# A change to a kernel

A Trainium2 kernel in Tile for eight cores. Each change is traced through the code before it is run; then its result is given, and at the end why.

## The inputs

From the reference program:

~~~python
kernel_name = 'mk_adj_ffn_d1_adj_r2_994187'
~~~

The reference program's inputs, by name, type and shape, before any split over the cores:

~~~text
x: bfloat16 [8192, 128]
adj: bfloat16 [8192, 8192]
L0_gnn_W: bfloat16 [128, 128]
L0_ffn_ln1_w: bfloat16 [128]
L0_ffn_ln2_w: bfloat16 [128]
L0_ffn_wq: bfloat16 [128, 128]
L0_ffn_wk: bfloat16 [64, 128]
L0_ffn_wv: bfloat16 [64, 128]
L0_ffn_wo: bfloat16 [128, 128]
L0_ffn_router_w: bfloat16 [8, 128]
L0_ffn_w1: bfloat16 [8, 341, 128]
L0_ffn_w2: bfloat16 [8, 128, 341]
L0_ffn_w3: bfloat16 [8, 341, 128]
~~~

## The kernel

This version passes the check below. Parts that the changes do not touch are left out, as marked.

~~~python
from contextlib import ExitStack
import ml_dtypes
import numpy as np
import concourse.bass as bass
from concourse import mybir
F32 = mybir.dt.float32
F16 = mybir.dt.float16
BF16 = mybir.dt.bfloat16
F8 = mybir.dt.float8e4
ACTF = mybir.ActivationFunctionType
ALU = mybir.AluOpType
AXX = mybir.AxisListType.X
NT, NC, NB = 8192, 8, 8
HID, NE = 341, 8
HF = HID * NE
NK = 22
PAIRS = [(t, e) for e in range(NE) for t in range(NK) if max(128 * t, HID * e) < min(128 * t + 128, HID * e + HID)]
NP = len(PAIRS)
N_AT = 16
def input_shard_spec():
    return {}
def _tables():
# ... lines 23 to 26 left out
    for c in range(NC):
        for j, f in enumerate((np.cos, np.sin)):
            rope[c, :, :, j] = np.tile(f(emb[c::8]).T, (4, 1)).reshape(128, NB, 128)
# ... lines 30 to 47 left out
    cst[:, NP + 1] = 1.0 - 2.0 * dup
    return rope.reshape(NC, 128, NB * 256), mask.reshape(NC, 128, 256).astype(ml_dtypes.bfloat16), cst, neg
def _gnn_order():
    t_in = [4.3 + 1.59 * (n + 1) for n in range(4 * NB)]
    s_ok = [1e9] * NB
    free, slot, ready, left = list(range(N_AT)), {}, {}, {}
    todo = [(i, b) for i in range(NB) for b in range(NB)]
    order, t, n = [], 4.3, 0
    while n < 4 * NB or todo:
        if n < 4 * NB and t_in[n] <= t and free:
# ... lines 58 to 62 left out
            if q == 3:
                s_ok[i] = t + (7.0 if i < NB - 1 else 4.0)
            order.append(("T", i, q))
            n += 1
            continue
        for i, b in todo:
            if ready.get((i, b // 2), 1e9) <= t and s_ok[b] <= t:
# ... lines 70 to 72 left out
                left[i, b // 2] -= 1
                if not left[i, b // 2]:
                    free.append(slot[i, b // 2])
                break
        else:
            t += 0.05
    return order, slot
def kernel(tc, ins, outs):
    nc = tc.nc
# ... lines 82 to 94 left out
    with es:
        sb = es.enter_context(tc.sbuf_pool(name="sb", bufs=1))
        wk = wk0 = es.enter_context(tc.sbuf_pool(name="wk", bufs=2))
        ps = es.enter_context(tc.psum_pool(name="ps", bufs=1))
        def ps_s(shape, dt=F32, name="s"):
            return ps.tile(shape, dt, name=name, tag="s", bufs=2)
        def ps_m(shape, dt=F32, name="m"):
            return ps.tile(shape, dt, name=name, tag="m", bufs=1)
        x_bf = sb.tile([128, NB, 128], BF16, name="x_bf")
        nc.sync.dma_start(out=x_bf[:], in_=x_src)
        idf = sb.tile([128, 128], F32, name="idf")
        nc.scalar.dma_start(out=idf[:], in_=id_d[:, :])
        wg_n = sb.tile([128, 128], BF16, name="wg_n")
        nc.scalar.dma_start(out=wg_n[:], in_=ins["L0_gnn_W"][:, :])
        cst = sb.tile([128, NP + 2], F32, name="cst")
        nc.scalar.dma_start(out=cst[:], in_=cst_d[:, :])
        wq_n = sb.tile([128, 128], BF16, name="wq_n")
        nc.scalar.dma_start(out=wq_n[:], in_=ins["L0_ffn_wq"][:, :])
        wkv_n = sb.tile([128, 128], BF16, name="wkv_n")
        nc.scalar.dma_start(out=wkv_n[0:64, :], in_=ins["L0_ffn_wk"][:, :])
        nc.scalar.dma_start(out=wkv_n[64:128, :], in_=ins["L0_ffn_wv"][:, :])
        wo_n = sb.tile([128, 128], BF16, name="wo_n")
        nc.scalar.dma_start(out=wo_n[:], in_=ins["L0_ffn_wo"][:, :])
        rw_n = sb.tile([8, 128], BF16, name="rw_n")
        nc.scalar.dma_start(out=rw_n[:], in_=ins["L0_ffn_router_w"][:, :])
        ln_n = sb.tile([128, 2], BF16, name="ln_n")
        nc.scalar.dma_start(out=ln_n[:, 0:1], in_=ins["L0_ffn_ln1_w"].rearrange("(c o) -> c o", o=1))
        nc.scalar.dma_start(out=ln_n[:, 1:2], in_=ins["L0_ffn_ln2_w"].rearrange("(c o) -> c o", o=1))
        mask = sb.tile([128, 8, 32], BF16, name="mask")
        idb = sb.tile([128, 128], BF16, name="idb")
        nc.vector.tensor_copy(idb[:], idf[:])
        idh = sb.tile([128, 128], F16, name="idh")
        nc.vector.tensor_copy(idh[:], idf[:])
        mhalf = sb.tile([128, 8], F32, name="mhalf")
        nc.gpsimd.memset(mhalf[:], -0.5)
        late = {"e": sb.tile([128, 8], F32, name="ebase")}
        nc.gpsimd.memset(late["e"][:], float(np.e))
        def powm(o, i, n):
            nc.gpsimd.tensor_tensor(o, i, mhalf[:, :n], ALU.pow)
        S_all = [sb.tile([128, NC, 128], F16, name=f"S{a}") for a in range(NB)]
        S_own = [sb.tile([128, 128], F16, name=f"So{a}") for a in range(NB)]
        KV = [sb.tile([128, NC, 192], F16, name=f"KV{a}") for a in range(NB)]
        KV_own = [sb.tile([128, 192], F16, name=f"KVo{a}") for a in range(NB)]
        Kp = [sb.tile([128, 8, 128], F16, name=f"Kp{a}") for a in range(NB)]
        QT = sb.tile([128, NB, 2, 128], F16, name="QT")
        V = [sb.tile([128, 8, 2, 33], F16, name=f"V{a}") for a in range(NB)]
        for a in range(NB):
            nc.gpsimd.memset(V[a][:, :, :, 32:33], 1.0)
        dinv = sb.tile([128, NB], F32, name="dinv")
        x1 = [sb.tile([128, 128], F32, name=f"x1_{a}") for a in range(NB)]
        mvx = sb.tile([128, NB, 2], F32, name="mvx")
        rrx = sb.tile([128, NB, 2], F32, name="rrx")
        R_all = [t[:].bitcast(BF16) for t in S_all]
        lsave = sb.tile([128, NB, 4], F32, name="lsave")
        fine = sb.tile([128, NB + 1], F32, name="fine")
        zero = sb.tile([128, 128], F16, name="zero")
        nc.gpsimd.memset(zero[:], 0.0)
        onef = sb.tile([128, 128], F32, name="onef")
        nc.gpsimd.memset(onef[:], 1.0)
        flag_own = sb.tile([128, 4], F32, name="flag_own")
        flag_all = sb.tile([128, NC, 4], F32, name="flag_all")
        diagP = []
        for t in range(4):
            P = sb.tile([128, 2, 2, 2, 128], BF16, name=f"dP{t}")
# ... lines 159 to 163 left out
        def allgather(dst, src, slot):
            inc = cc.remote_dma_broadcast_einops(dst, src, remote_sem=cc.sems[slot], repeat="R p f -> S p R f")
            cc.wait_inc(cc.sems[slot], inc, acquire=[dst])
        acc = [ps.tile([128, 4, 128], F32, name=f"acc{i}", tag=f"acc{i}", bufs=1) for i in range(2)]
        acc_started = [False, False]
        def acc_mm(i, lhsT, rhs):
            t = acc[i % 2]
            nc.tensor.matmul(t[:, i // 2, :], lhsT, rhs, start=not acc_started[i % 2], stop=True, skip_group_check=True)
            acc_started[i % 2] = True
        gnn = ExitStack()
        anp = gnn.enter_context(tc.sbuf_pool(name="anp", bufs=3))
        atp = gnn.enter_context(tc.sbuf_pool(name="atp", bufs=1))
        s32 = atp.tile([128, NB, 128], F32, name="s32")
        AT_slots = [atp.tile([128, 2, NC, 128], BF16, name=f"at{i}") for i in range(N_AT)]
        order, slot = _gnn_order()
        WgT = sb.tile([128, 128], BF16, name="WgT")
# ... lines 180 to 182 left out
        mv0 = sb.tile([128, NB, 2], F32, name="mv0")
        for a in range(NB):
            st = wk.tile([128, 6], F32, name="st")
            nc.vector.bn_stats(st[:], x_bf[:, a, :])
            nc.vector.bn_aggr(mv0[:, a, :], st[:])
        ve0 = sb.tile([128, NB], F32, name="ve0")
        nc.vector.tensor_scalar(ve0[:], mv0[:, :, 1], 1e-5, None, ALU.add)
        r0 = sb.tile([128, NB], F32, name="r0")
        powm(r0[:], ve0[:], NB)
        def support(a):
            ln = wk.tile([128, 128], F16, name="ln")
            nc.vector.tensor_scalar(ln[:], x_bf[:, a, :], mv0[:, a, 0:1], r0[:, a : a + 1], ALU.subtract, ALU.mult)
            yield "m"
            pt = ps_m([128, 128], F16)
            nc.tensor.transpose(pt[:], ln[:], idh[:])
            lnT = wk.tile([128, 128], F16, name="lnT")
            nc.vector.tensor_copy(lnT[:], pt[:])
            yield "m"
            pp = ps_m([128, 128])
            nc.tensor.matmul(pp[:], lnT[:], WgT[:], start=True, stop=True)
            nc.vector.tensor_copy(s32[:, a, :], pp[:])
        rs = {}
        def transposes(a, q):
            if q == 0:
                rs[a] = wk.tile([128, 4], F32, name="rs")
            An = anp.tile([128, 2048], BF16, name="An")
            nc.sync.dma_start(out=An[:], in_=a_src[:, a].rearrange("o p j -> (o p) j")[:, q * 2048 : q * 2048 + 2048])
            if q < 3:
                junk = wk.tile([128, 2048], BF16, name="junk", bufs=1)
                nc.scalar.activation(junk[:], An[:], ACTF.Copy, accum_out=rs[a][:, q : q + 1])
            else:
                junk = wk.tile([128, 1024], BF16, name="junk8", bufs=1)
                nc.vector.scalar_tensor_tensor(junk[:], An[:, 0:1024], 1.0, An[:, 1024:2048], ALU.mult, ALU.add, accum_out=rs[a][:, q : q + 1])
            pt = ps_s([128, 2, NC, 128], BF16)
            Av = An[:].rearrange("p (b l c) -> p b c l", b=2, c=NC)
            for b2 in range(2):
# ... lines 219 to 222 left out
        def degrees(a):
            r3 = wk.tile([128, 1], F32, name="r3")
            nc.vector.tensor_reduce(r3[:], rs[a][:], AXX, ALU.add)
            deg = wk.tile([128, 1], F32, name="deg")
            nc.vector.tensor_scalar(deg[:], r3[:], 1.0, None, ALU.add)
            powm(dinv[:, a : a + 1], deg[:], 1)
        def send_support(a):
            nc.vector.tensor_scalar(S_own[a][:], s32[:, a, :], dinv[:, a : a + 1], None, ALU.mult)
            allgather(S_all[a][:], S_own[a][:], a)
        def product(i, b):
            if b == i:
                acc_mm(i, idh[:], S_own[i][:])
            at = AT_slots[slot[i, b // 2]]
            for c in range(NC):
                acc_mm(i, at[:, b % 2, c, :], S_all[b][:, c, :])
        lnw = sb.tile([128, 2], F32, name="lnw")
        Wn = sb.tile([128, 3, 128], BF16, name="Wn")
        Wr = sb.tile([128, 3, 128], BF16, name="Wr")
        WvT = sb.tile([128, 64], BF16, name="WvT")
        WoT = sb.tile([128, 128], BF16, name="WoT")
        RwT = sb.tile([128, 8], F32, name="RwT")
        def att_weights():
            nc.sync.dma_start(out=mask[:], in_=mask_d[:, :, :][bass.ds(pid, 1)].rearrange("o p l -> (o p) l"))
            nc.vector.tensor_copy(lnw[:], ln_n[:])
            def rot_weights(m, src):
                for u in range(2):
                    wn = Wn[:, m, :].rearrange("c (g u f d) -> c g u f d", g=2, u=2, f=2)[:, :, u]
                    wr = Wr[:, m, :].rearrange("c (g u f d) -> c g u f d", g=2, u=2, f=2)[:, :, u]
                    nc.vector.tensor_copy(wn, src)
                    nc.vector.tensor_scalar(wr[:, :, 0, :], src[:, :, 1, :], -1.0, None, ALU.mult)
                    nc.vector.tensor_copy(wr[:, :, 1, :], src[:, :, 0, :])
# ... lines 254 to 256 left out
            qn = wk.tile([128, 128], BF16, name="qn", bufs=1)
# ... lines 258 to 265 left out
            qn = wk.tile([128, 128], BF16, name="qn", bufs=1)
# ... lines 267 to 279 left out
        def bank(shape, dt=F32):
            spare["n"] += 1
            tag = spare["tags"][spare["n"] % len(spare["tags"])]
            return ps.tile(shape, dt, name="bk", tag=tag, bufs=1)
        def head(a):
            t1 = wk.tile([128, 128], F32, name="t1", bufs=1)
            nc.scalar.activation(t1[:], acc[a % 2][:, a // 2, :], ACTF.Relu, scale=dinv[:, a : a + 1])
            nc.vector.tensor_tensor(x1[a][:], t1[:], x_bf[:, a, :], ALU.add)
            st = wk.tile([128, 6], F32, name="st")
            nc.vector.bn_stats(st[:], x1[a][:])
            nc.vector.bn_aggr(mvx[:, a, :], st[:])
            v2 = wk.tile([128, 2], F32, name="v2")
            nc.gpsimd.tensor_scalar(v2[:, 0:1], mvx[:, a, 1:2], 1.0 + 1e-6, 1e-11, ALU.mult, ALU.add)
            nc.gpsimd.tensor_scalar(v2[:, 1:2], mvx[:, a, 1:2], 1e-5, None, ALU.add)
            powm(rrx[:, a, :], v2[:], 2)
        def tail(a):
            first = a == 0
            early = "twk" not in late
            wk = wk0 if early else late["twk"]
            rp = wk.tile([128, 2, 128], F32, name="rp", bufs=2 if early else 3)
            nc.sync.dma_start(out=rp[:].rearrange("p t l -> p (t l)"), in_=rope_src[:, a])
            hn = wk.tile([128, 128], F32, name="hn", bufs=2 if early else 3)
# ... lines 302 to 305 left out
            hT = wk.tile([128, 2, 128], BF16, name="hT", bufs=2 if early else 3)
            nc.scalar.activation(hT[:, 0, :], pt[:], ACTF.Copy, scale=lnw[:, 0:1])
            nc.vector.scalar_tensor_tensor(hT[:, 1, :], pt[:], lnw[:, 0:1], hT[:, 0, :], ALU.mult, ALU.subtract)
            yield "m"
            pn = ps_s([128, 512])[:] if first else bank([128, 512])[:]
            pn = pn[:, 0:384].rearrange("p (m l) -> p m l", m=3)
            for m in (2, 0, 1):
                for u in range(2):
                    nc.tensor.matmul(pn[:, m, :], Wn[:, m, :], hT[:, u, :], start=(u == 0), stop=(u == 1))
            ta = wk.tile([128, 3, 128], F32, name="ta", bufs=2 if early else 3)
            cosb = rp[:, 0:1, :]
            if first:
                nc.vector.tensor_tensor(ta[:, 2, :], pn[:, 2, :], rp[:, 0, :], ALU.mult)
            else:
                nc.vector.tensor_tensor(ta[:], pn, cosb.to_broadcast([128, 3, 128]), ALU.mult)
            if not first:
                yield "m"
            pr = ps_s([128, 512])[:] if first else bank([128, 512])[:]
            prv = pr[:, 0:384].rearrange("p (m l) -> p m l", m=3)
            for m in (2, 0, 1):
# ... lines 326 to 330 left out
            tb = wk.tile([128, 3, 128], F32, name="tb", bufs=2 if early else 3)
            nc.vector.tensor_tensor(tb[:, 2, :], prv[:, 2, :], rp[:, 1, :], ALU.mult)
            ks = wk.tile([128, 128], F32, name="ks", bufs=2 if early else 3)
            nc.vector.tensor_tensor(ks[:], ta[:, 2, :], tb[:, 2, :], ALU.add)
            nc.scalar.copy(KV_own[a][:, 128:192], pr[:, 384:448])
            k16 = wk.tile([128, 128], F16, name="k16", bufs=2 if early else 3)
            nc.vector.tensor_scalar(k16[:], ks[:], cst[:, NP + 1 : NP + 2], None, ALU.mult)
            nc.vector.scalar_tensor_tensor(KV_own[a][:, 0:128], ks[:], cst[:, NP : NP + 1], k16[:], ALU.mult, ALU.add)
            allgather(KV[a][:], KV_own[a][:], NB + a)
            if first:
                nc.vector.tensor_tensor(ta[:, 0:2, :], pn[:, 0:2, :], cosb.to_broadcast([128, 2, 128]), ALU.mult)
            nc.vector.tensor_tensor(tb[:, 0:2, :], prv[:, 0:2, :], rp[:, 1:2, :].to_broadcast([128, 2, 128]), ALU.mult)
            nc.vector.tensor_tensor(QT[:, a], ta[:, 0:2, :], tb[:, 0:2, :], ALU.add)
            for _ in range(1 if first else 3):
                yield "w"
            yield "x"
            nc.vector.tensor_copy(Kp[a][:].rearrange("p s (c r) -> p s c r", c=NC), KV[a][:, :, 0:128].rearrange("p c (s r) -> p s c r", r=16))
            vt = wk.tile([128, 4, 128], F16, name="vt", bufs=2 if early else 3)
# ... lines 349 to 351 left out
        def vtail(a):
            vt = vts[a]
            yield "m"
            pv = bank([128, 4, 128], F16)
            for t in range(4):
                nc.tensor.transpose(pv[:, t, :], vt[:, t, :], idh[:])
            for h in range(2):
                (nc.scalar.copy if a < 3 else nc.vector.tensor_copy)(V[a][:, 4 * h : 4 * h + 4, :, 0:32], pv[:, :, 64 * h : 64 * h + 64].rearrange("p t (g d) -> p t g d", g=2))
        def open_pools():
            late["moe"] = es.enter_context(tc.sbuf_pool(name="moe", bufs=1, reuse_waits="tile"))
            late["twk"] = es.enter_context(tc.sbuf_pool(name="twk", bufs=1, reuse_waits="tile"))
            late["mwk"] = es.enter_context(tc.sbuf_pool(name="mwk", bufs=2, reuse_waits="tile"))
        def moe_weights():
            moe, mwk = late["moe"], late["mwk"]
            wn = []
            for n in ("L0_ffn_w1", "L0_ffn_w3"):
                w = moe.tile([128, NK, 128], BF16, name=n[-2:] + "n")
# ... lines 369 to 374 left out
            w2n = moe.tile([128, NK * 128], BF16, name="w2n")
            nc.vector.memset(w2n[:, HF:], 0.0)
            nc.sync.dma_start(out=w2n[:, 0:HF].rearrange("c (e h) -> c e h", e=NE), in_=ins["L0_ffn_w2"][:, :, :].rearrange("e c h -> c e h"))
            late["W1T"] = W1T = moe.tile([128, NK, 128], BF16, name="W1T")
            late["W3T"] = W3T = moe.tile([128, NK, 128], BF16, name="W3T")
            late["W2T"] = W2T = moe.tile([128, NP, 128], BF16, name="W2T")
            late["R_own"] = [moe.tile([128, 128], BF16, name=f"Ro{a}") for a in range(NB)]
# ... lines 382 to 402 left out
        def front(a):
            mwk, yb = late["mwk"], ybs[a]
            pt = ps_m([128, 128], F16)
            nc.tensor.transpose(pt[:], yb[:].rearrange("p h d -> p (h d)"), idh[:])
            yT = mwk.tile([128, 128], F16, name="yT")
            nc.vector.tensor_copy(yT[:], pt[:])
            yr = mwk.tile([128, 128], F32, name="yr")
# ... lines 410 to 413 left out
            xa = mwk.tile([128, 128], F32, name="xa")
            nc.vector.tensor_tensor(xa[:], po[:], yr[:], ALU.add)
            sq = mwk.tile([128, 128], F32, name="sq")
            ss = mwk.tile([128, 1], F32, name="ss")
            nc.vector.scalar_tensor_tensor(sq[:], xa[:], 1.0, xa[:], ALU.mult, ALU.mult, accum_out=ss[:])
            ms = mwk.tile([128, 1], F32, name="ms")
            nc.vector.tensor_scalar(ms[:], ss[:], 1.0 / 128, 1e-6, ALU.mult, ALU.add)
            rf = mwk.tile([128, 1], F32, name="rf")
            powm(rf[:], ms[:], 1)
            yield "w"
            yield "x"
            base = mwk.tile([128, 128], F32, name="base")
            nc.gpsimd.tensor_tensor(base[:], xa[:], x1[a][:], ALU.add)
            fl = mwk.tile([128, 128], F32, name="fl")
            nc.vector.tensor_scalar(fl[:], xa[:], rf[:], None, ALU.mult)
            yield "w"
            yield "m"
            pf = ps_m([128, 128])
            nc.tensor.transpose(pf[:], fl[:], idf[:])
            fTb = mwk.tile([128, 128], F16, name="fTb")
            nc.vector.tensor_scalar(fTb[:], pf[:], lnw[:, 1:2], None, ALU.mult)
            fT = mwk.tile([128, 128], F32, name="fT")
            nc.vector.tensor_scalar(fT[:], pf[:], lnw[:, 1:2], None, ALU.mult)
            yield "w"
            yield "m"
            pr = ps_m([128, 8])
            nc.tensor.matmul(pr[:], fT[:], RwT[:], start=True, stop=True)
            lg = mwk.tile([128, 8], F32, name="lg")
            nc.vector.tensor_copy(lg[:], pr[:])
            m8 = mwk.tile([128, 8], F32, name="m8")
            nc.vector.max(m8[:], lg[:])
            nm = mwk.tile([128, 1], F32, name="nm")
            nc.vector.tensor_scalar(nm[:], m8[:, 0:1], -1.0, None, ALU.mult)
            yield "w"
            yield "x"
            ex = mwk.tile([128, 8], F32, name="ex")
            Z = mwk.tile([128, 1], F32, name="Z")
            nc.scalar.activation(ex[:], lg[:], ACTF.Exp, bias=nm[:], accum_out=Z[:])
            em = mwk.tile([128, 8], F32, name="em")
            s2_ = mwk.tile([128, 1], F32, name="s2_")
            nc.vector.scalar_tensor_tensor(em[:], lg[:], m8[:, 1:2], ex[:], ALU.is_ge, ALU.mult, accum_out=s2_[:])
            den = mwk.tile([128, 1], F32, name="den")
            nc.vector.scalar_tensor_tensor(den[:], Z[:], 1e-9, s2_[:], ALU.mult, ALU.add)
            rd = mwk.tile([128, 1], F32, name="rd")
            nc.vector.reciprocal(rd[:], den[:])
            gt = mwk.tile([128, 8], F32, name="gt")
            nc.vector.tensor_scalar(gt[:], em[:], rd[:], None, ALU.mult)
            fronts[a] = fTb, gt, base
        def experts(a, send=None):
            mwk, W1T, W3T, W2T, R_own = (late[n] for n in ("mwk", "W1T", "W3T", "W2T", "R_own"))
            fTb, gt, base = fronts[a]
            hh = [mwk.tile([128, 2, 128], BF16, name="hh", bufs=NK) for _ in range(NK // 2)]
            def act_part(n, h):
                th = mwk.tile([128, 2, 128], F32, name="th")
                nc.scalar.activation(th[:], h[:, 0:2], ACTF.Tanh, scale=0.5)
                qq = mwk.tile([128, 2, 128], F32, name="qq")
                nc.vector.scalar_tensor_tensor(qq[:], th[:], 1.0, h[:, 0:2], ALU.add, ALU.mult)
                nc.vector.tensor_tensor(hh[n][:], qq[:], h[:, 2:4], ALU.mult)
            for n in range(NK // 2):
                h = ps.tile([128, 4, 128], F32, name="h13", tag=f"acc{n % 2}", bufs=1)
                for j in range(2):
                    nc.tensor.matmul(h[:, j, :], W1T[:, 2 * n + j, :], fTb[:], start=True, stop=True)
                for j in range(2):
                    nc.tensor.matmul(h[:, 2 + j, :], W3T[:, 2 * n + j, :], fTb[:], start=True, stop=True)
                yield "A"
                act_part(n, h)
                yield "B"
            prev = [base, None]
            for half in range(2):
                pm = ps.tile([128, 4, 128], F32, name="pm", tag=f"acc{(half + 1) % 2}", bufs=1)
                for e4 in range(4):
                    mine = [k for k in range(NP) if PAIRS[k][1] == 4 * half + e4]
                    for k in mine:
                        t = PAIRS[k][0]
                        nc.tensor.matmul(pm[:, e4, :], hh[t // 2][:, t % 2, :], W2T[:, k, :], start=(k == mine[0]), stop=(k == mine[-1]))
                    if e4 == 1:
                        yield "B"
                yield "A"
                for e4 in range(4):
                    e = half * 4 + e4
                    if e4 and late.get("fine"):
                        yield "A"
                    nxt = mwk.tile([128, 128], F32, name=f"mo{e % 2}")
                    if prev[e % 2] is None:
                        nc.vector.tensor_scalar(nxt[:], pm[:, e4, :], gt[:, e : e + 1], None, ALU.mult)
                    else:
                        nc.vector.scalar_tensor_tensor(nxt[:], pm[:, e4, :], gt[:, e : e + 1], prev[e % 2][:], ALU.mult, ALU.add)
                    prev[e % 2] = nxt
                if half == 0:
                    yield "B"
            nc.vector.tensor_tensor(R_own[a][:], prev[0][:], prev[1][:], ALU.add)
            dst, slot = send(a) if send else (R_all[a], 2 * NB + a)
            allgather(dst, R_own[a][:], slot)
            nc.sync.dma_start(out=out_v[a], in_=dst)
        def last_tile(a, fill, rest, check):
            mwk, W1T, W3T, W2T, R_own = (late[n] for n in ("mwk", "W1T", "W3T", "W2T", "R_own"))
            yb = ybs[a]
            wm = ps_s([128, 2, 512])
            def warm(n):
                for _ in range(n):
                    nc.tensor.matmul(wm[:, 0, 0:128], idb[:], idb[:], start=True, stop=True)
            pt = ps_m([128, 128], F16)
            nc.tensor.transpose(pt[:], yb[:].rearrange("p h d -> p (h d)"), idh[:])
            for f in rest:
                f()
            next(check)
            fill(1)
            warm(8)
            yT = mwk.tile([128, 128], F16, name="yT")
            nc.vector.tensor_copy(yT[:], pt[:])
            po = ps_m([128, 128])
            nc.tensor.matmul(po[:], yT[:], WoT[:], start=True, stop=True)
            warm(8)
            fill(1)
            xa = mwk.tile([128, 128], F32, name="xa")
            nc.vector.tensor_tensor(xa[:], po[:], late["yr"][:], ALU.add)
            sq = mwk.tile([128, 128], F32, name="sq")
            ss = mwk.tile([128, 1], F32, name="ss")
            nc.vector.scalar_tensor_tensor(sq[:], xa[:], 1.0, xa[:], ALU.mult, ALU.mult, accum_out=ss[:])
            ms = mwk.tile([128, 1], F32, name="ms")
            nc.vector.tensor_scalar(ms[:], ss[:], 1.0 / 128, 1e-6, ALU.mult, ALU.add)
            rf = mwk.tile([128, 1], F32, name="rf")
            powm(rf[:], ms[:], 1)
            fill(2)
            warm(14)
            fl = mwk.tile([128, 128], F32, name="fl")
            nc.vector.tensor_scalar(fl[:], xa[:], rf[:], None, ALU.mult)
            base = mwk.tile([128, 128], F32, name="base")
            nc.gpsimd.tensor_tensor(base[:], xa[:], x1[a][:], ALU.add)
            pf = ps_m([128, 128])
            nc.tensor.transpose(pf[:], fl[:], idf[:])
            fill(2)
            warm(8)
            fTb = mwk.tile([128, 128], F16, name="fTb")
            nc.vector.tensor_scalar(fTb[:], pf[:], lnw[:, 1:2], None, ALU.mult)
            fT = mwk.tile([128, 128], F32, name="fT")
            nc.vector.tensor_scalar(fT[:], pf[:], lnw[:, 1:2], None, ALU.mult)
            def gates():
                pr = ps_m([128, 8])
                nc.tensor.matmul(pr[:], fT[:], RwT[:], start=True, stop=True)
                lg = mwk.tile([128, 8], F32, name="lg")
                nc.vector.tensor_copy(lg[:], pr[:])
                m8 = mwk.tile([128, 8], F32, name="m8")
                nc.vector.max(m8[:], lg[:])
                yield
                df = mwk.tile([128, 8], F32, name="df")
                nc.vector.tensor_scalar(df[:], lg[:], m8[:, 0:1], None, ALU.subtract)
                ex = mwk.tile([128, 8], F32, name="ex")
                nc.gpsimd.tensor_tensor(ex[:], late["e"][:], df[:], ALU.pow)
                yield
                em = mwk.tile([128, 8], F32, name="em")
                s2_ = mwk.tile([128, 1], F32, name="s2_")
                Z = mwk.tile([128, 1], F32, name="Z")
                nc.vector.tensor_reduce(Z[:], ex[:], AXX, ALU.add)
                nc.vector.scalar_tensor_tensor(em[:], lg[:], m8[:, 1:2], ex[:], ALU.is_ge, ALU.mult, accum_out=s2_[:])
                yield
                den = mwk.tile([128, 1], F32, name="den")
                nc.vector.scalar_tensor_tensor(den[:], Z[:], 1e-9, s2_[:], ALU.mult, ALU.add)
                rd = mwk.tile([128, 1], F32, name="rd")
                nc.vector.reciprocal(rd[:], den[:])
                gt = mwk.tile([128, 8], F32, name="gt")
                nc.vector.tensor_scalar(gt[:], em[:], rd[:], None, ALU.mult)
                late["gt"] = gt
            fill(100)
            G = gates()
            hhs = []
            banks = {}
            state = {"k": 0, "prev": base, "mo": 0}
            def bank_of(e):
                b = {0: "acc0", 1: "acc0", 2: "acc1", 3: "acc1", 4: "o", 5: "o", 6: "m", 7: "acc0"}[e]
                if (e, b) not in banks:
                    t = ps.tile([128, 4, 128], F32, name="pm", tag=b, bufs=1)
                    for e2 in range(NE):
                        if {0: 0, 1: 0, 2: 1, 3: 1, 4: 2, 5: 2, 6: 3, 7: 4}[e2] == {0: 0, 1: 0, 2: 1, 3: 1, 4: 2, 5: 2, 6: 3, 7: 4}[e]:
                            banks[e2, {0: "acc0", 1: "acc0", 2: "acc1", 3: "acc1", 4: "o", 5: "o", 6: "m", 7: "acc0"}[e2]] = t
                return banks[e, b][:, e % 2, :]
            def down(avail):
                while state["k"] < NP and PAIRS[state["k"]][0] < avail:
                    t, e = PAIRS[state["k"]]
                    first = state["k"] == 0 or PAIRS[state["k"] - 1][1] != e
                    end = state["k"] == NP - 1 or PAIRS[state["k"] + 1][1] != e
                    if e == 7 and first:
                        gate(1)
                    nc.tensor.matmul(bank_of(e), hhs[t // 4][:, t % 4, :], W2T[:, state["k"], :], start=first, stop=end)
                    state["k"] += 1
            def gate(upto):
                while state["mo"] <= upto:
                    e = state["mo"]
                    nxt = R_own[a] if e == NE - 1 else mwk.tile([128, 128], F32, name=f"mo{e % 2}")
                    nc.vector.scalar_tensor_tensor(nxt[:], bank_of(e), late["gt"][:, e : e + 1], state["prev"][:], ALU.mult, ALU.add)
                    state["prev"] = nxt
                    state["mo"] += 1
            for g, t0 in enumerate(range(0, NK, 4)):
                n = min(4, NK - t0)
                h = ps_s([128, 2, 4, 128], name="hl")
                for u, W in enumerate((W1T, W3T)):
                    for j in range(n):
                        nc.tensor.matmul(h[:, u, j, :], W[:, t0 + j, :], fTb[:], start=True, stop=True)
                if g == 0:
                    next(G)
                    next(check)
                if g >= 2:
                    down(4 * (g - 1))
                sl = wk.tile([128, 2, 2, 2, 128], BF16, name="P", bufs=3)
                sl = sl[:].rearrange("p g s h q -> p (g s h q)").bitcast(F32).rearrange("p (t q) -> p t q", t=4)
                nc.scalar.activation(sl[:, 0:n, :], h[:, 0, 0:n, :], ACTF.Silu)
                hh = diagP[g // 2][:, g % 2].rearrange("p s h q -> p (s h) q")
                nc.vector.scalar_tensor_tensor(hh[:, 0:n, :], sl[:, 0:n, :], 2.0, h[:, 1, 0:n, :], ALU.mult, ALU.mult)
                hhs.append(hh)
                if g < 3:
                    next(G, None)
                if g == 3:
                    next(check, None)
                    gate(1)
                if g == 4:
                    gate(3)
            down(NK)
            gate(NE - 1)
            allgather(R_all[a], R_own[a][:], 2 * NB + a)
            nc.sync.dma_start(out=out_v[a], in_=R_all[a])
        def check_rows():
            lf = lsave[:].rearrange("p a h -> p (a h)")
            lo = wk.tile([128, 4 * NB], F32, name="lo", bufs=1)
            nc.vector.tensor_scalar(lo[:], lf, 1e-30, None, ALU.is_ge)
            hi = wk.tile([128, 4 * NB], F32, name="hi", bufs=1)
            nc.vector.scalar_tensor_tensor(hi[:], lf, 1e36, lo[:], ALU.is_le, ALU.mult, accum_out=fine[:, NB : NB + 1])
            nf = wk.tile([128, 1], F32, name="nf", bufs=1)
            nc.vector.tensor_reduce(nf[:], fine[:], AXX, ALU.add)
            bad = wk.tile([128, 1], F32, name="bad", bufs=1)
            nc.vector.tensor_scalar(bad[:], nf[:], 128.0 * NB + 4 * NB - 0.5, None, ALU.is_lt)
            yield "m"
            pb = ps_m([128, 1])
            nc.tensor.matmul(pb[:], onef[:], bad[:], start=True, stop=True)
            nc.vector.tensor_copy(flag_own[:], pb[:].to_broadcast([128, 4]))
            allgather(flag_all[:], flag_own[:], 3 * NB)
            yield "x"
            fs = wk.tile([1, 1], F32, name="fs", bufs=1)
            nc.vector.tensor_reduce(fs[:], flag_all[0:1, :, 0], AXX, ALU.add)
            late["flag"] = fi = sb.tile([1, 1], mybir.dt.int32, name="fi")
            nc.vector.tensor_copy(fi[:], fs[:])
        def with_maximum():
            flat = [t[:].rearrange("p g s h q -> p (g s h q)") for t in diagP]
            neg = flat[0]
            nc.sync.dma_start(out=neg, in_=neg_d[:, :, :][bass.ds(pid, 1)].rearrange("o p l -> (o p) l"))
            def rows(a, g, h2, kg):
                sc = ps_s([128, 512])
                gs = slice(64 * g, 64 * g + 64)
                nc.tensor.matmul(sc[:], QT[gs, a, h2, :], Kp[kg // 2][gs, 4 * (kg % 2) : 4 * (kg % 2) + 4, :], start=True, stop=True)
                if kg < 2 * a:
                    return sc[:]
                sm = flat[1].bitcast(F32)
                nc.vector.tensor_tensor(sm, sc[:], neg[:, 512 * (kg - 2 * a) : 512 * (kg - 2 * a) + 512], ALU.add)
                return sm
            for a in range(NB):
                n = 2 * a + 2
                gm = wk.tile([128, 4, 16], F32, name="gm", bufs=1)
                for g in range(2):
                    for h2 in range(2):
                        for kg in range(n):
                            nc.vector.tensor_reduce(gm[:, 2 * g + h2, kg : kg + 1], rows(a, g, h2, kg), AXX, ALU.max)
                mx = wk.tile([128, 4], F32, name="mx", bufs=1)
                nc.vector.tensor_reduce(mx[:], gm[:, :, 0:n], AXX, ALU.max)
                nm = wk.tile([128, 4], F32, name="nmx", bufs=1)
                nc.vector.tensor_scalar(nm[:], mx[:], -SC, None, ALU.mult)
                O = ps.tile([128, 4, 33], F32, name="O", tag="o", bufs=1)
                for g in range(2):
                    for h2 in range(2):
                        for kg in range(n):
                            h = 2 * g + h2
                            P = wk.tile([128, 2, 2, 2, 128], BF16, name="P", bufs=3)
                            P = P[:].rearrange("p g s h q -> p (g s h q)")
                            nc.scalar.activation(P[:, 0:512], rows(a, g, h2, kg), ACTF.Exp, scale=SC, bias=nm[:, h : h + 1])
                            pt = ps_m([128, 4, 128], BF16)
                            for t in range(4):
                                nc.tensor.transpose(pt[:, t, :], P[:, 128 * t : 128 * t + 128], idb[:])
                            PT = flat[2 + kg % 2][:, 0:512].rearrange("p (t q) -> p t q", t=4)
                            nc.vector.tensor_copy(PT, pt[:])
                            for t in range(4):
                                nc.tensor.matmul(O[:, h, :], PT[:, t, :], V[kg // 2][:, 4 * (kg % 2) + t, g, :], start=(h == 0 and kg == 0 and t == 0), stop=True, skip_group_check=True)
                rl = wk.tile([128, 4], F32, name="rl")
                nc.vector.reciprocal(rl[:], O[:, :, 32])
                yb = wk.tile([128, 4, 32], F16, name="yb", bufs=NB)
                nc.vector.tensor_tensor(yb[:], O[:, :, 0:32], rl[:].rearrange("p (h o) -> p h o", o=1).to_broadcast([128, 4, 32]), ALU.mult)
                ybs[a] = yb
                for _ in front(a):
                    pass
                again = lambda a: (KV[a][:].rearrange("p c f -> p (c f)")[:, 0:1024].rearrange("p (c f) -> p c f", c=NC).bitcast(BF16), 3 * NB + 1 + a)
                for _ in experts(a, again):
                    pass
        SC = float(32.0**-0.5)
        def scores(a, s0):
            diag = s0 >= 8 * a
            q0 = 16 * (s0 - 8 * a) if diag else 0
            sc = ps_s([128, 2, 2, 2, 128])
            for s2 in range(2):
                s = s0 + s2
                for g in range(2):
                    gs = slice(64 * g, 64 * g + 64)
                    nc.tensor.matmul(sc[:, g, s2, :, q0:], Kp[s // 8][gs, s % 8, :], QT[gs, a, :, q0:], start=True, stop=True)
            P = diagP[q0 // 32] if diag else wk.tile([128, 2, 2, 2, 128], BF16, name="P", bufs=3)
            Pf = P[:].rearrange("p g s h q -> p (g s h) q")
            nc.scalar.activation(Pf[:, :, q0:], sc[:].rearrange("p g s h q -> p (g s h) q")[:, :, q0:], ACTF.Exp, scale=SC)
            return P
        def causal(s0, a, P):
            if s0 >= 8 * a:
                q0 = 16 * (s0 - 8 * a)
                Pf = P[:].rearrange("p g s h q -> p (g s h) q")
                nc.vector.tensor_tensor(Pf[:, :, q0 : q0 + 32], Pf[:, :, q0 : q0 + 32], mask[:], ALU.mult)
        ybs = {}
        cur = {}
        def values(a, s0, P):
            while ("vtail", s0 // 8) not in ended:
                run(("vtail",))
            if s0 == 0:
                cur["O"] = ps.tile([128, 4, 33], F32, name="O", tag="o", bufs=1)
            O = cur["O"]
            for s2 in range(2):
# ... lines 731 to 740 left out
        def normalise(defer=None):
            while finish:
                a, O = finish.pop()
                rl = wk.tile([128, 4], F32, name="rl")
# ... lines 745 to 747 left out
                yb = wk.tile([128, 4, 32], F16, name="yb", bufs=NB)
                nc.vector.tensor_tensor(yb[:], O[:, :, 0:32], rl[:].rearrange("p (h o) -> p h o", o=1).to_broadcast([128, 4, 32]), ALU.mult)
                ybs[a] = yb
                if defer is not None:
                    defer.append(lambda: nc.vector.tensor_copy(lsave[:, a, :], O[:, :, 32]))
                    continue
                ok = wk.tile([128, 128], F16, name="ok", bufs=1)
# ... lines 755 to 758 left out
        def start(kind, i, make):
            if (kind, i) not in started:
                started.add((kind, i))
                gens.append([kind, i, make(), "B" if kind == "experts" else "x"])
        def run(kinds, m=1):
            for it in [it for it in gens if it[0] in kinds]:
                if it[3] == "m":
                    if not m:
                        continue
                    m -= 1
                if it[0] == "experts" and it[3] != m:
                    continue
                try:
                    it[3] = next(it[2])
                except StopIteration:
                    gens.remove(it)
                    ended.add((it[0], it[1]))
            return m
        late_steps = []
        def gnn_step():
            nonlocal pos
            if pos == len(order):
                return False
            k, i, j = order[pos]
            pos += 1
            if k == "P":
                product(i, j)
                left[i] -= 1
                if not left[i]:
                    head(i)
                return True
            transposes(i, j)
            for a in range(NB):
# ... lines 792 to 799 left out
            if j == 3:
                degrees(i)
                if i == NB - 1:
                    send_support(i)
                else:
                    late_steps.append(lambda: send_support(i))
            return True
        def start_tails():
            for a in range(NB):
                n = 3 if "twk" in late else 2
                if not left[a] and (a < n or ("tail", a - n) in ended):
                    start("tail", a, lambda: tail(a))
                if ("tail", a) in ended:
                    start("vtail", a, lambda: vtail(a))
        def tails():
            return all(("vtail", i) in ended for i in range(NB))
        def posts():
            if pos < len(order):
                return
            if ("w", 0) not in started:
                gnn.close()
                open_pools()
                spare["tags"] = ["m", "acc0", "acc1"]
                start("w", 0, moe_weights)
            if not tails():
                return
            ready = ("w", 0) in ended
            if ready:
# ... lines 828 to 835 left out
        def side():
            start_tails()
            run(("w",), run(("vtail", "tail", "front", "check"), len(spare["tags"])))
        while ("tail", 0) not in ended:
            gnn_step()
            if not left[0]:
                gnn_step()
            posts()
# ... lines 844 to 846 left out
        for a, s0 in quanta:
            while ("tail", a) not in ended:
                gnn_step()
                posts()
# ... lines 851 to 854 left out
            P = scores(a, s0)
# ... lines 856 to 865 left out
        sl0 = wk.tile([128, 1], F32, name="sl0", bufs=1)
        nc.scalar.activation(sl0[:], mhalf[:, 0:1], ACTF.Silu)
        late["yr"] = yr = late["mwk"].tile([128, 128], F32, name="yr")
        nc.vector.tensor_scalar(yr[:], x1[NB - 1][:], mvx[:, NB - 1, 0:1], rrx[:, NB - 1, 1:2], ALU.subtract, ALU.mult)
        for s_, a_, P_ in pend:
            values(a_, s_, P_)
        rest = []
        normalise(rest)
        def fine7():
            ok = wk.tile([128, 128], F16, name="ok", bufs=1)
            nc.vector.scalar_tensor_tensor(ok[:], ybs[NB - 1][:].rearrange("p h d -> p (h d)"), 0.0, zero[:], ALU.mult, ALU.is_equal, accum_out=fine[:, NB - 1 : NB])
        late["fine"] = True
        def fill(n):
            for _ in range(n):
                if n > 9 and not any(it[0] in ("experts", "front") for it in gens) and ("experts", NB - 2) in ended:
                    break
                posts()
                run(("experts",), "A")
                run(("front",), 1)
                run(("experts",), "B")
        last_tile(NB - 1, fill, rest + [fine7], check_rows())
        manual.close()
        anybad = nc.values_load(late["flag"][0:1, 0:1], min_val=0, max_val=1024)
        with tc.If(anybad > 0):
            with_maximum()
~~~

## The check

Each version is built for the chip and then run in the instruction-level simulator with its race detector on. The run must end, and the outputs must be finite and agree with the reference within bounds. A version can fail by a data race, a semaphore race, a deadlock, NaN or inf, wrong values, a read of memory that it has not written, or a refusal by the build. The simulator fills memory that was never written with NaN and refuses most reads of bytes that still belong to an earlier tile. Tile gives a tile its slot at its first write; tiles of one tag take their slots in the order in which the code first writes them, while other ready work may be reordered; a deadlock over slots is found when the kernel is built. The race detector takes semaphore waits and drains, with what follows from them, as order. Queue order serves between TensorE's matmuls and transposes, except in the row-tile case below; on another engine it does not order a compute instruction's write after an earlier compute instruction's read, whatever the distance. It also counts as data races, when nothing orders them, two engines on one PSUM bank and 32-partition quadrant, reads included; two matmuls from different row tiles of one tiling mode into one bank and quadrant; and two Pool instructions in which different Q7 cores both read or both write the same 16 partitions, the cores being counted from each operand's start partition. A wait on an engine's compute instruction covers its earlier compute instructions. Most reads of SBUF or PSUM bytes last written under another tensor's name are refused, padding included.

## Change 1, to the kernel above

~~~diff
--- before.py
+++ after.py
@@ -514,17 +514,14 @@
                     nc.tensor.matmul(wm[:, 0, 0:128], idb[:], idb[:], start=True, stop=True)
             pt = ps_m([128, 128], F16)
             nc.tensor.transpose(pt[:], yb[:].rearrange("p h d -> p (h d)"), idh[:])
-            for f in rest:
-                f()
-            next(check)
-            fill(1)
-            warm(8)
+            rest[0]()
+            warm(5)
             yT = mwk.tile([128, 128], F16, name="yT")
             nc.vector.tensor_copy(yT[:], pt[:])
             po = ps_m([128, 128])
             nc.tensor.matmul(po[:], yT[:], WoT[:], start=True, stop=True)
-            warm(8)
-            fill(1)
+            warm(5)
+            rest[1]()
             xa = mwk.tile([128, 128], F32, name="xa")
             nc.vector.tensor_tensor(xa[:], po[:], late["yr"][:], ALU.add)
             sq = mwk.tile([128, 128], F32, name="sq")
@@ -534,16 +531,16 @@
             nc.vector.tensor_scalar(ms[:], ss[:], 1.0 / 128, 1e-6, ALU.mult, ALU.add)
             rf = mwk.tile([128, 1], F32, name="rf")
             powm(rf[:], ms[:], 1)
-            fill(2)
-            warm(14)
+            fill(1)
+            warm(6)
+            next(check)
             fl = mwk.tile([128, 128], F32, name="fl")
             nc.vector.tensor_scalar(fl[:], xa[:], rf[:], None, ALU.mult)
             base = mwk.tile([128, 128], F32, name="base")
             nc.gpsimd.tensor_tensor(base[:], xa[:], x1[a][:], ALU.add)
             pf = ps_m([128, 128])
             nc.tensor.transpose(pf[:], fl[:], idf[:])
-            fill(2)
-            warm(8)
+            warm(4)
             fTb = mwk.tile([128, 128], F16, name="fTb")
             nc.vector.tensor_scalar(fTb[:], pf[:], lnw[:, 1:2], None, ALU.mult)
             fT = mwk.tile([128, 128], F32, name="fT")
@@ -556,6 +553,7 @@
                 m8 = mwk.tile([128, 8], F32, name="m8")
                 nc.vector.max(m8[:], lg[:])
                 yield
+                fill(1)
                 df = mwk.tile([128, 8], F32, name="df")
                 nc.vector.tensor_scalar(df[:], lg[:], m8[:, 0:1], None, ALU.subtract)
                 ex = mwk.tile([128, 8], F32, name="ex")
@@ -574,19 +572,17 @@
                 gt = mwk.tile([128, 8], F32, name="gt")
                 nc.vector.tensor_scalar(gt[:], em[:], rd[:], None, ALU.mult)
                 late["gt"] = gt
-            fill(100)
             G = gates()
             hhs = []
             banks = {}
-            state = {"k": 0, "prev": base, "mo": 0}
+            state = {"k": 0, "prev": None, "mo": 0, "acc": base}
+            where = (("o", "m", "acc0", "acc1", "s"), (0, 0, 1, 1, 2, 2, 3, 4))
             def bank_of(e):
-                b = {0: "acc0", 1: "acc0", 2: "acc1", 3: "acc1", 4: "o", 5: "o", 6: "m", 7: "acc0"}[e]
-                if (e, b) not in banks:
-                    t = ps.tile([128, 4, 128], F32, name="pm", tag=b, bufs=1)
-                    for e2 in range(NE):
-                        if {0: 0, 1: 0, 2: 1, 3: 1, 4: 2, 5: 2, 6: 3, 7: 4}[e2] == {0: 0, 1: 0, 2: 1, 3: 1, 4: 2, 5: 2, 6: 3, 7: 4}[e]:
-                            banks[e2, {0: "acc0", 1: "acc0", 2: "acc1", 3: "acc1", 4: "o", 5: "o", 6: "m", 7: "acc0"}[e2]] = t
-                return banks[e, b][:, e % 2, :]
+                b = where[1][e]
+                if b not in banks:
+                    tag = where[0][b]
+                    banks[b] = ps_s([128, 8, 128])[:, 0:4] if tag == "s" else ps.tile([128, 4, 128], F32, name="pm", tag=tag, bufs=1)[:]
+                return banks[b][:, e % 2, :]
             def down(avail):
                 while state["k"] < NP and PAIRS[state["k"]][0] < avail:
                     t, e = PAIRS[state["k"]]
@@ -599,8 +595,15 @@
             def gate(upto):
                 while state["mo"] <= upto:
                     e = state["mo"]
-                    nxt = R_own[a] if e == NE - 1 else mwk.tile([128, 128], F32, name=f"mo{e % 2}")
-                    nc.vector.scalar_tensor_tensor(nxt[:], bank_of(e), late["gt"][:, e : e + 1], state["prev"][:], ALU.mult, ALU.add)
+                    nxt = mwk.tile([128, 128], F32, name=f"mo{e % 2}")
+                    if e % 2 == 0:
+                        nc.scalar.activation(nxt[:], bank_of(e), ACTF.Copy, scale=late["gt"][:, e : e + 1])
+                        if e > 1:
+                            nc.vector.tensor_tensor(state["acc"][:], state["prev"][:], state["acc"][:], ALU.add)
+                    else:
+                        nc.vector.scalar_tensor_tensor(nxt[:], bank_of(e), late["gt"][:, e : e + 1], state["prev"][:], ALU.mult, ALU.add)
+                        if e == NE - 1:
+                            nc.vector.tensor_tensor(R_own[a][:], nxt[:], state["acc"][:], ALU.add)
                     state["prev"] = nxt
                     state["mo"] += 1
             for g, t0 in enumerate(range(0, NK, 4)):
@@ -611,6 +614,7 @@
                         nc.tensor.matmul(h[:, u, j, :], W[:, t0 + j, :], fTb[:], start=True, stop=True)
                 if g == 0:
                     next(G)
+                if g == 1:
                     next(check)
                 if g >= 2:
                     down(4 * (g - 1))
@@ -620,14 +624,18 @@
                 hh = diagP[g // 2][:, g % 2].rearrange("p s h q -> p (s h) q")
                 nc.vector.scalar_tensor_tensor(hh[:, 0:n, :], sl[:, 0:n, :], 2.0, h[:, 1, 0:n, :], ALU.mult, ALU.mult)
                 hhs.append(hh)
-                if g < 3:
+                if g == 0:
+                    next(G)
+                if g == 2:
+                    fill(100)
+                if g == 3:
+                    next(G)
                     next(G, None)
-                if g == 3:
-                    next(check, None)
                     gate(1)
                 if g == 4:
-                    gate(3)
+                    gate(2)
             down(NK)
+            next(check, None)
             gate(NE - 1)
             allgather(R_all[a], R_own[a][:], 2 * NB + a)
             nc.sync.dma_start(out=out_v[a], in_=R_all[a])
~~~

### Trace

1. Hunks in order.
- Hunk 1: after the yb transpose into tag "m", the loop over `rest`, `next(check)`, `fill(1)` and `warm(8)` become `rest[0]()` and `warm(5)`. After `po`, `fill(1)` becomes `rest[1]()`.
- Hunk 2: `fill(2)`, `warm(14)` become `fill(1)`, `warm(6)`, `next(check)`. After `pf`, `fill(2)` goes.
- Hunk 3: `fill(1)` enters `gates` after its first yield.
- Hunk 4: `fill(100)` leaves this place; `state` gains "acc" = `base`; expert banks become "o","m","acc0","acc1","s" for e pairs 01, 23, 45, then 6, 7.
- Hunk 5: `gate` puts even experts on ScalarE and adds pairs into `base`.
- Hunks 6 to 7: the second `next(check)` moves to g=1, `fill(100)` to g=2, the last two `G` steps and `gate(1)` to g=3, `gate(2)` to g=4, and the third `next(check)` after `down(NK)`.

2. Does indexing `rest` lose an entry? The list is what `normalise(rest)` appended plus `fine7`. The lambda appended there captures `a` and `O` of `normalise` by name, so two appended lambdas would both write the same `lsave` row and leave one row unwritten, which the passing version could not survive. One lambda it is: `rest[0]` copies `O[:, :, 32]`, `rest[1]` is `fine7`. Both are called before the first `next(check)`, which reads `lsave` and `fine`. Every byte of those that tile 7 owes is still written first.

3. Does the PSUM tag "m" (one slot) ever have two interleaved owners? The sequence is pt, read by `yT`; po, read by `xa`, with only `fine7` between, which has no PSUM; pf, read by `fTb` and `fT`, with only `warm(4)` between; pr in `gates`, read by `lg` before the yield; pb at g=1, read into `flag_own` before its yield. The printed `front` segments begin and finish each "m" tile between yields as well. Bank 1 takes "m" at its first matmul, which needs the trips of `down`.

4. `down` by hand. e covers columns 341e to 341e+341, so e0: t0-2, e1: t2-5, e2: t5-7, e3: t7-10, e4: t10-13, e5: t13-15, e6: t15-18, e7: t18-21.
- g=2, `down(4)`: e0 t0,1,2 and e1 t2,3, bank "o".
- g=3, `down(8)`: e1 t4,5 finish; e2 t5,6,7 and e3 t7, bank "m".
- g=4, `down(12)`: e3 t8,9,10 finish; e4 t10,11, "acc0".
- g=5, `down(16)`: e4, e5 and e6 t15, "acc1".
- `down(NK)`: rest of e6, then e7 in "s".
So "m" is claimed at g=3, after `fill(100)` at g=2 and after pb at g=1; "acc0" at g=4. The "o" claim at g=2 follows the readers of tile 7's O, `yb` and `rest[0]` among them. No later `ps_m` occurs in `last_tile`: the third check step uses only SBUF.

5. Tag "s" has two slots. wm is last written by `warm(4)`, before h of g=0. Does bank 4 wait on something behind it? The tile `[128, 8, 128]` F32 is 4096 bytes, the same as h `[128, 2, 4, 128]`. It follows h of g=5 and replaces h of g=4, whose Silu and `hh` readers are already in the code. Its view `[:, 0:4]` with index 7 % 2 = 1 stays in the first 2 KiB bank. No cycle there.

6. Accumulation bits: the Trainium skill's page on PSUM says a first_mm clears the bits of the whole bank and quadrants. Are two groups open in one bank? PAIRS runs by e, and e0 ends before e1 starts in "o", likewise in "m" and "acc0"; e6 and e7 have separate banks. The data of the finished group stays.

7. `gates` by hand. The first `next(G)`, at g=0 before Silu, gives lg and m8. The second, at g=0 after `hh`, runs `fill(1)`, df and ex. At g=3, the third gives Z, em and s2_, the fourth ends in gt and `StopIteration`, absorbed by the default. `gate(1)` comes after, so `late["gt"]` exists. The `gate(1)` inside `down` for e=7 occurs when "mo" is already 3 and does nothing. `fill` does not hold `G` in `gens`, so a generator is not re-entered.

8. Gating sums. e0: mo0 = m0 on ScalarE. e1: mo1 = m1 + mo0. e2: mo0 = m2, then acc = mo1 + base. e3: mo1 = m3 + mo0. e4 and e6 add (m2+m3) and (m4+m5). e7: mo1 = m7 + mo0, then `R_own` = mo1 + acc. All eight and `base` are counted once. `gate(2)` at g=4 reads e2, complete at g=3; `gate(1)` at g=3 reads e0 and e1, complete in `down(8)`. An ACT Copy with a `[128,1]` F32 scale reading PSUM is legal and appears for `hT`. The in-place write of `base` has identical operands element for element, and the Pool write before it is a tracked dependency. Bank sharing: ScalarE reads e0 while VectorE reads e1 or TensorE writes e1 in the same bank; these are accesses to one tile, and same-bank pairs of two engines are serialised.

9. Slots in `mwk` (two per tag, `hh` apart) with the reduced filling. Could tile 7's tiles sit in front of an open front's? With front(6) open mid-way, xa(6) and xa(7) take both slots; base(7) precedes base(6), which needs at most base(5), released by experts(5), whose instructions need neither. fTb(7) is held through g=5. lg(7), m8(7) and ex(7) are now held across `fill(100)`, leaving one slot each for front(6), whose uses of a slot all lie within its own steps or wait on nothing of tile 7. gt(7) and mo0/mo1 come after `fill(100)`, so they queue behind experts(6).

10. Two fronts open at once would be another matter: xa(7) would wait for xa(5), whose reader base(5) is queued behind base(7). Is that reached? `posts` is partly left out, so the starting rule cannot be read; the printed lines show no such state. Fronts of earlier tiles have the whole attention of tile 7 to proceed.

11. Does `fill(100)` still drain? An experts generator has 11 trips for the hidden groups and about ten more with `late["fine"]`, one A and one B per fill trip, so roughly 20 trips; 100 covers several tiles, and five trips... the removed ones sum to 1+1+2+2 = 6 against 1+1 = 2 now, four fewer. The break condition requires experts(6) ended. After that no acc0 or acc1 user is pending before g=4.

12. Exchanges: the flag uses `cc.sems[24]`, tile 6's result `cc.sems[22]`, tile 7's 23. Their program order changes (flag before tile 6's result), but each has its own semaphore and the order is the same on all cores. `flag_all` is read after the wait in `allgather` that acquires it; moving that read to the end only lengthens the distance.

13. Weighing: no fault follows from the printed lines. The riskiest new access is bank "m" used for experts 2 and 3 beside the fronts' use of the same single slot; it closes because `fill(100)` stands at g=2 and the first e2 matmul comes in `down(8)` at g=3. The remaining doubt is a slot cycle of step 10 through the unseen part of `posts`. The forecast is that the version passes.

Verdict before the run: it passes the check (chance of passing: 80 in 100).

### Result

The version passed the check.

## Why change 1 passed

A near version deadlocked:

~~~text
concourse.bass_interp.DeadlockException: Deadlock detected!
Tile pm_6191 (needed by I-6192, InstMatmult from kernel.py::488) is waiting for a slot of tag 'acc0' of pool 'ps' (bufs=1); all of that tag's slots are held by pm_6178.
If the tiles on a line above must be live at the same time, raise bufs= for their tag or give some of them another tag.
Core 0, ins I-6193, InstMatmult from kernel.py::488 deadlocked waiting for instruction I-6192, InstMatmult from kernel.py::488 to start in instruction I-6193
Core 0, ins I-6194, InstMatmult from kernel.py::488 deadlocked waiting for instruction I-6193, InstMatmult from kernel.py::488 to start in instruction I-6194
[cut]
~~~

From that version to this one:

~~~diff
--- before.py
+++ after.py
@@ -577,12 +577,11 @@
             banks = {}
             state = {"k": 0, "prev": None, "mo": 0, "acc": base}
+            where = (("o", "m", "acc0", "acc1", "s"), (0, 0, 1, 1, 2, 2, 3, 4))
             def bank_of(e):
-                b = {0: "acc0", 1: "acc0", 2: "acc1", 3: "acc1", 4: "o", 5: "o", 6: "m", 7: "acc0"}[e]
-                if (e, b) not in banks:
-                    t = ps.tile([128, 4, 128], F32, name="pm", tag=b, bufs=1)
-                    for e2 in range(NE):
-                        if {0: 0, 1: 0, 2: 1, 3: 1, 4: 2, 5: 2, 6: 3, 7: 4}[e2] == {0: 0, 1: 0, 2: 1, 3: 1, 4: 2, 5: 2, 6: 3, 7: 4}[e]:
-                            banks[e2, {0: "acc0", 1: "acc0", 2: "acc1", 3: "acc1", 4: "o", 5: "o", 6: "m", 7: "acc0"}[e2]] = t
-                return banks[e, b][:, e % 2, :]
+                b = where[1][e]
+                if b not in banks:
+                    tag = where[0][b]
+                    banks[b] = ps_s([128, 8, 128])[:, 0:4] if tag == "s" else ps.tile([128, 4, 128], F32, name="pm", tag=tag, bufs=1)[:]
+                return banks[b][:, e % 2, :]
             def down(avail):
                 while state["k"] < NP and PAIRS[state["k"]][0] < avail:
~~~

Tile gives a slot at first write, in code order, and frees it after the last access. At g=2, `down(4)` writes the first expert bank, then `fill(100)` traces the remaining `experts` steps, and only g=3 finishes expert 1 and reads the bank through `gate(1)`. A tag claimed there stays held across all of `fill(100)`. `experts` claims `tag=f"acc{n % 2}"` and `tag=f"acc{(half + 1) % 2}"`; the printed `front` segments and the check use "m".

The line that keeps it right is `where = (("o", "m", "acc0", "acc1", "s"), ...)`: the bank held over the fill is "o", last used by tile 7's O, already read by `yb` and `rest[0]()`. "m" is claimed at g=3 and "acc0" at g=4, after the fill.

The near version maps experts 0 and 1 to "acc0". Its message has `pm_6191` waiting for "acc0", held by `pm_6178`. Counting back from the diff's hunk header, kernel.py::488 is the `pm` matmul in `experts`, so the waiter is its half 1. The holder is likely the last tile's first bank, whose remaining matmuls and `gate(1)` come later. The kernel before the change had the same mapping, protected by `fill(100)` before any bank.

On a chip. No chip run of this version is shown, and a pass in the simulator leaves that open.

The trace in hindsight. The forecast was right. Steps 4 and 11 decided it: the trips of `down` put "m" and "acc0" after `fill(100)`, and the recount of pairs and of `4 * (g - 1)` agrees. The gap is "o": step 4 checks its earlier readers but never asks whether `fill(100)` claims it, and step 13 names "m" as the riskiest access.
Step 3 is false in "with only `fine7` between": `warm(5)` also stands between `po` and `xa`, and it writes PSUM, in `wm` of tag "s"; the finding on "m" stands.
Step 1 is false in one detail: `gate(1)` already stood at g=3 before the change, so only the last two `G` steps move there. Nothing later rests on it.
Step 9 rests partly on unprinted parts of `front` and on the unprinted starting rule. Step 10 leaves the two-fronts cycle open on `posts`; the pass settles that no slot cycle arises in this build.

To carry over. When a drain of other work such as `fill(100)` is moved between the first write and the last read of a single-slot PSUM tile, list every tag the drained code claims and check that the held tile's tag is not among them.
